# A change to a kernel

A Trainium2 kernel in raw Bass. Each change is traced through the code before it is run; then its result is given, and at the end why.

## The inputs

From the reference program:

~~~python
kernel_name = 'mk_adj_ffn_d1_adj_r2_925aa3'
_drawn_inputs = setup_inputs
def setup_inputs(seed: int=0):
    np.random.seed(seed)
    _w = jnp.asarray
    def _rec_inputs():
        import jax
        import jax.numpy as jnp
        _gk = jax.random.key(seed)
        x = -0.0003929 + 0.9999 * jax.random.normal(jax.random.fold_in(_gk, 1), (64, 128, 256), jnp.float32)
        _a = jax.random.bernoulli(jax.random.fold_in(_gk, 2), 0.0625, (128, 128))
        _a = jnp.logical_or(_a, jnp.swapaxes(_a, -1, -2))
        _a = jnp.logical_or(_a, jnp.eye(128, dtype=bool))
        _af = _a.astype(jnp.float32)
        _af = _af * jax.random.uniform(jax.random.fold_in(_gk, 3), (128, 128), jnp.float32, 0.05, 1)
        adj = _af
        return (x, adj)
    x, adj = _rec_inputs()
    def _L0_gnn_setup():
        import jax, jax.numpy as jnp
        import numpy as np
        B, N, F_IN, F_OUT = (16, 1024, 256, 256)
        key = jax.random.key(seed)
        k1, k2, k3 = jax.random.split(key, 3)
        x = jax.random.normal(k1, (B, N, F_IN), dtype=jnp.float32)
        adj = jax.random.uniform(k2, (N, N), dtype=jnp.float32)
        bound = np.sqrt(6.0 / F_OUT)
        weight = jax.random.uniform(k3, (F_IN, F_OUT), dtype=jnp.float32, minval=-bound, maxval=bound)
        bias = jnp.zeros((F_OUT,), dtype=jnp.float32)
        return {'x': x, 'adj': adj, 'weight': weight, 'bias': bias}
    _L0_gnn_all = _L0_gnn_setup()
    _L0_gnn_in = {k: v for k, v in _L0_gnn_all.items() if k in ('weight', 'bias')}
    del _L0_gnn_all
    def _L0_ffn_setup():
        import jax, jax.numpy as jnp
        import numpy as np
        D_MODEL = 256
        NUM_EXPERTS = 8
        TOP_K = 2
        FFN_MULT = 2
        HIDDEN = FFN_MULT * D_MODEL
        BATCH, SEQ = (4, 1024)
        key = jax.random.key(seed)
        k_x, k_g, k_bg, k_w1, k_w3, k_w2 = jax.random.split(key, 6)
        sd = 1.0 / np.sqrt(D_MODEL).astype(np.float32)
        sh = 1.0 / np.sqrt(HIDDEN).astype(np.float32)
        return {'x': jax.random.normal(k_x, (BATCH, SEQ, D_MODEL), dtype=jnp.float32), 'Wg': jax.random.normal(k_g, (D_MODEL, NUM_EXPERTS), dtype=jnp.float32) * sd, 'bg': jax.random.normal(k_bg, (NUM_EXPERTS,), dtype=jnp.float32) * 0.01, 'W1': jax.random.normal(k_w1, (NUM_EXPERTS, D_MODEL, HIDDEN), dtype=jnp.float32) * sd, 'W3': jax.random.normal(k_w3, (NUM_EXPERTS, D_MODEL, HIDDEN), dtype=jnp.float32) * sd, 'W2': jax.random.normal(k_w2, (NUM_EXPERTS, HIDDEN, D_MODEL), dtype=jnp.float32) * sh}
    _L0_ffn_all = _L0_ffn_setup()
    _L0_ffn_in = {k: v for k, v in _L0_ffn_all.items() if k in ('Wg', 'bg', 'W1', 'W3', 'W2')}
    del _L0_ffn_all
    return {'x': x, 'adj': adj, 'L0_gnn_weight': _L0_gnn_in['weight'], 'L0_gnn_bias': _L0_gnn_in['bias'], 'L0_ffn_Wg': _L0_ffn_in['Wg'], 'L0_ffn_bg': _L0_ffn_in['bg'], 'L0_ffn_W1': _L0_ffn_in['W1'], 'L0_ffn_W3': _L0_ffn_in['W3'], 'L0_ffn_W2': _L0_ffn_in['W2']}
def setup_inputs(seed=0):
    import zlib
    import numpy as np
    out = dict(_drawn_inputs(seed))
    spreads = {'L0_gnn_bias': (0.0, 0.1)}
    factors = {}
    for name, (base, spread) in spreads.items():
        noise = np.random.default_rng([zlib.crc32(name.encode()), seed]).standard_normal(out[name].shape)
        drawn = base * np.exp(spread * noise) if base else spread * noise
        out[name] = jnp.asarray(drawn.astype(out[name].dtype))
    for name, factor in factors.items():
        out[name] = (out[name] * factor).astype(out[name].dtype)
    return out
~~~

## The kernel

This version passes the check below. Parts that the changes do not touch are left out, as marked.

~~~python
from contextlib import ExitStack
import concourse.bass as bass
from concourse import mybir
ALU = mybir.AluOpType
ACT = mybir.ActivationFunctionType
F32 = mybir.dt.float32
F16 = mybir.dt.float16
BF16 = mybir.dt.bfloat16
I32 = mybir.dt.int32
U32 = mybir.dt.uint32
AX_X = mybir.AxisListType.X
P = 128
EPS = 1e-5
class Steps:
    def __init__(self, engine, semaphore):
        self.engine, self.semaphore, self.at, self.done = engine, semaphore, 0, 0
    def mark(self, instruction):
        instruction.then_inc(self.semaphore, 1)
        self.done += 1
    def wait(self):
        self.engine.wait_ge(self.semaphore, self.at + self.done)
    def link(self, instruction):
        self.mark(instruction)
        self.wait()
    def restart(self, at):
        self.at, self.done = at, 0
def build(nc, x, adj, gnn_w, gnn_b, wg, bg, w1, w3, w2, out):
    B, N, D = x.shape
    E, _, HID = w1.shape
    T = B * N
    TOP = 2
    assert N == P and D == 2 * P and HID == 4 * P and T % (4 * P) == 0
    KC = D // P
    HC = HID // P
    G = 4
    NG = T // (G * P)
    TILE = 2 * P
    NT = T * TOP // TILE + E - 1
    NTP = NT + 1
    REGION = T + TILE
    ROW = D + 8
    TOKEN, MARGIN, FIRST = D, D + 1, D + 2
    PIECE = KC * HID
    SLOT = 3 * PIECE
    PER_GROUP = G * P * TOP // TILE
    LEAD = 7
    ROUTED = LEAD - 1
    EARLY = ROUTED * PER_GROUP - (E - 1)
    PER_STEP = 2
    SQUARES, CUTS = 4, 4
    PAIR = 2
    FIRST_CUT = SQUARES
    assert HC * D == PIECE and PAIR * SQUARES == E and PAIR * CUTS == E and FIRST_CUT + CUTS == LEAD + 1
    INTERLEAVED = PER_STEP * (NG - 2 - LEAD)
    assert (NG - LEAD) % 2 == 1 and INTERLEAVED < EARLY and (NT - EARLY) % 2 == 0
    DVE_PIECES = 5
    LOW_MADE = {0: DVE_PIECES - 1, 1: DVE_PIECES, 3: DVE_PIECES + 1, 4: DVE_PIECES + 2, 5: DVE_PIECES + 3}
    X_SCALE = 2.0 ** 11
    DVE_LINKS = {"cut": 36, "tiles": 36}
    ROUTER = 4
    DOWN = (5, 7)
    TURN = 6
    SUM = 7
    tokens_in = x.rearrange("b n d -> (b n) d")
    routed = nc.dram_tensor("routed", (E * REGION + TILE, ROW), F32).ap()
    with ExitStack() as ctx:
        def sb(name, shape, dt):
            return ctx.enter_context(nc.sbuf_tensor(name, shape, dt))
        def sem(name):
            return ctx.enter_context(nc.semaphore(name))
        bank = [ctx.enter_context(nc.psum_tensor(f"bank{i}", [P, 512], F32)) for i in range(8)]
        ident32 = sb("ident32", [P, P], F32)
        ident16 = sb("ident16", [P, P], F16)
        before = sb("before", [P, P], BF16)
# ... lines 75 to 162 left out
        tanh = sb("tanh", [P, 2, 2], F32)
        gate = sb("gate", [P, 2, 2], F32)
        adj_loaded = sem("adj_loaded")
        bias_loaded = sem("bias_loaded")
# ... lines 167 to 226 left out
        w_low_pool = sem("w_low_pool")
        w_scaled_pool = sem("w_scaled_pool")
        counts_ready = sem("counts_ready")
        pad_at_ready = sem("pad_at_ready")
        tiles_ready = sem("tiles_ready")
        x_turned = sem("x_turned")
        xt_ready = sem("xt_ready")
        own_ready = sem("own_ready")
        gate_ready = sem("gate_ready")
        scale_step = sem("scale_step")
        table_step = sem("table_step")
        sum_taken = sem("sum_taken")
        margin_ready = sem("margin_ready")
        tanh_ready = sem("tanh_ready")
        up_ready = sem("up_ready")
        silu_ready = sem("silu_ready")
        hid_ready = sem("hid_ready")
        hid_high = sem("hid_high")
        hid_low = sem("hid_low")
        down_ready = sem("down_ready")
        y_ready = sem("y_ready")
        def phase1_steps(engine, step, between, steps=None):
            def pairs(n0, n1, kind):
                base = steps.at + steps.done if steps is not None else 0
                with engine.Fori(0, (n1 - n0) // 2) as i:
                    for k in range(2):
                        if steps is not None:
                            steps.restart(i * (2 * DVE_LINKS[kind]) + (base + k * DVE_LINKS[kind]))
                        step(i * 2 + (n0 + k), (n0 + k) % 2, kind)
                        assert steps is None or steps.done == DVE_LINKS[kind], (kind, steps.done)
                if steps is not None:
                    steps.restart(base + (n1 - n0) * DVE_LINKS[kind])
            for n in range(SQUARES):
                step(n, n % 2, "squares")
            step(SQUARES, SQUARES % 2, "scales")
            pairs(FIRST_CUT + 1, LEAD, "cut")
            step(LEAD, LEAD % 2, "cut")
            between()
            step(LEAD + 1, (LEAD + 1) % 2, "tiles")
            step(LEAD + 2, (LEAD + 2) % 2, "tiles")
            pairs(LEAD + 3, NG - 2, "tiles")
            step(NG - 2, (NG - 2) % 2, "tiles")
            step(NG - 1, (NG - 1) % 2, "last")
            step(NG, NG % 2, "end")
        def early(n, par, k):
            return (n - (LEAD + 1)) * PER_STEP + k, ((par - (LEAD + 1)) * PER_STEP + k) % 2
        def tiles_after(engine, tile, after={}):
            for i in range(INTERLEAVED, EARLY):
                tile(i, i % 2)
                if i in after:
                    after[i]()
            with engine.Fori(0, (NT - EARLY) // 2 - 1) as i:
                for k in range(2):
                    tile(i * 2 + (EARLY + k), (EARLY + k) % 2)
            tile(NT - 2, (NT - 2) % 2)
            tile(NT - 1, (NT - 1) % 2)
        def is_first(n, k=1):
            return isinstance(n, int) and n < k
        block = ctx.enter_context(nc.Block())
        @block.sync
        def _(sp):
            sp.dma_start(adj_sb[:, :], adj).then_inc(adj_loaded, 16)
            sp.dma_start(bias_row[:, 0, :], gnn_b.rearrange("(a d) -> a d", a=1)).then_inc(bias_loaded, 16)
            sp.dma_start(xg[:, 0, :, :], tokens_in[0:G * P, :].rearrange("(t p) d -> p t d", p=P)
                         ).then_inc(x_loaded[0], 16)
            sp.dma_start(gw_sb[:, :, :], gnn_w.rearrange("(c p) d -> p c d", p=P)).then_inc(gnn_loaded, 16)
            sp.dma_start(wg_sb[:, :, :], wg.rearrange("(c p) e -> p c e", p=P)).then_inc(router_loaded, 16)
            sp.dma_start(bg_sb[:, :], bg.partition_broadcast(P)).then_inc(router_loaded, 16)
            sp.dma_start(xg[:, 1, :, :], tokens_in[G * P:2 * G * P, :].rearrange("(t p) d -> p t d", p=P)
                         ).then_inc(x_loaded[1], 16)
            def load_weights(n):
                for e in range(n * PAIR, (n + 1) * PAIR):
                    for j, (w, c) in enumerate(((w1, KC), (w3, KC), (w2, HC))):
                        at = (e + 1) * SLOT + j * PIECE
                        sp.dma_start(weights[:, at:at + PIECE].rearrange("p (c h) -> p c h", c=c),
                                     w[e].rearrange("(c p) h -> p c h", p=P)).then_inc(w_loaded[n], 16)
            sp.wait_ge(bias_cut_ready, 1)
            for j in range(3):
                sp.dma_start(bias3[j:j + 1, :], bias_cut[:, j, :]).then_inc(bias_moved, 16)
            load_weights(0)
            def load_tile(i, par):
                if not is_first(i, 2):
                    sp.wait_ge(x_turned, i - 1)
                    sp.wait_ge(margin_ready, i - 1)
                at = sp.value_load(tile_row[0:1, bass.ds(i, 1)], min_val=0, max_val=E * REGION)
                sp.dma_start(xr[:, par, :, :],
                             routed[bass.ds(at, TILE), :].rearrange("(c p) w -> p c w", p=P)
                             ).then_inc(rows_loaded[par], 16)
            def step(n, par, kind):
                if kind != "end":
                    sp.wait_ge(h1_done, (n + 1) * G)
                    sp.dma_start(out[bass.ds(n * (G * P), G * P), :].rearrange("(t p) d -> p t d", p=P),
                                 h1[:, par, :, :]).then_inc(h1_stored[par], 16)
                    if not (isinstance(n, int) and n + 2 >= NG):
                        sp.dma_start(xg[:, par, :, :], tokens_in[bass.ds((n + 2) * (G * P), G * P), :].rearrange(
                            "(t p) d -> p t d", p=P)).then_inc(x_loaded[par], 16)
                if kind == "squares" and n + 1 < SQUARES:
                    load_weights(n + 1)
                if kind == "tiles":
# ... lines 326 to 328 left out
            def first_tiles():
                sp.wait_ge(tiles_ready, 1)
                for par in range(2):
                    sp.wait_ge(scattered[par], 16 * TOP * G * ((ROUTED + 1 - par) // 2))
                load_tile(0, 0)
                load_tile(1, 1)
# ... lines 335 to 346 left out
            sp.wait_ge(tiles_ready, 2)
            with sp.Fori(0, (NT - EARLY) // 2) as i:
                for k in range(2):
                    load_tile(i * 2 + (EARLY + k), (EARLY + k) % 2)
        @block.gpsimd
        def _(pool):
            steps = Steps(pool, pool_step)
            nc.gpsimd.memset(ident32[:, :], 0.0)
            nc.gpsimd.memset(ident16[:, :], 0.0)
# ... lines 356 to 375 left out
            nc.gpsimd.iota(pad_rows[:, :, TOKEN].bitcast(I32), pattern=[[P, 2]], base=T,
                           channel_multiplier=1).then_inc(consts_ready, 1)
            pool.wait_ge(consts_ready, 1)
            pool.dma_start(routed[E * REGION:E * REGION + TILE, :].rearrange("(c p) w -> p c w", p=P),
                           pad_rows[:, :, :]).then_inc(blank_stored, 16)
            pool.dma_start(out[T:T + TILE, :].rearrange("(c p) d -> p c d", p=P),
                           pad_rows[:, :, 0:D]).then_inc(dump_stored, 16)
            def low_parts(n, par):
                for t in range(G):
                    pool.wait_ge(high_ready, n * G + t + 1)
                    nc.gpsimd.tensor_tensor(rows16[:, par, t, D:2 * D], xn2[:, par, t, :], rows16[:, par, t, 0:D],
                                            ALU.subtract).then_inc(low_ready, 1)
            def scatter(n, par):
                pool.wait_ge(low_ready, (n + 1) * G)
                pool.wait_ge(places_ready, n + 1)
                pool.sem_inc(pool_passed)
                for t in range(G):
                    for k in range(TOP):
                        pool.indirect_dma_start(
                            routed, bass.IndirectOffsetOnAxis(ap=slot_index[:, par, k, t:t + 1], axis=0),
                            rows[:, par, t, :], None).then_inc(scattered[par], 16)
            def low_weights(n):
                e = (n - FIRST_CUT) * PAIR + 1
                piece = weights[:, bass.ds((e + 1) * SLOT + 2 * PIECE, PIECE)]
                pool.wait_ge(w_high, (n - FIRST_CUT + 1) * 3 * PAIR)
                pool.sem_inc(pool_passed)
                nc.gpsimd.tensor_tensor(piece, piece, w_scale[:, 0:1].to_broadcast([P, PIECE]), ALU.mult
                                        ).then_inc(w_scaled_pool, 1)
                pool.wait_ge(w_scaled_pool, n - FIRST_CUT + 1)
                pool.sem_inc(pool_passed)
                nc.gpsimd.tensor_tensor(halves[:, bass.ds(e * (2 * SLOT) + 5 * PIECE, PIECE)], piece,
                                        halves[:, bass.ds(e * (2 * SLOT) + 4 * PIECE, PIECE)], ALU.subtract
                                        ).then_inc(w_low_pool, 1)
            def add(i, par):
                pool.wait_ge(y_ready, i + 1)
                if not is_first(i):
                    pool.wait_ge(y_added, i * 32)
                pool.sem_inc(pool_passed)
                for c in range(2):
                    pool.indirect_dma_start(
                        out, bass.IndirectOffsetOnAxis(ap=target[:, par, c:c + 1], axis=0),
                        y[:, par, c, :], None, compute_op=ALU.add).then_inc(y_added, 16)
            def step(n, par, kind):
                if kind == "tiles":
                    low_parts(n - 1, 1 - par)
                    if is_first(n, LEAD + 2):
                        scatter(n - 2, par)
                    else:
                        i, tile_par = early(n, par, 0)
                        add(i - 1, 1 - tile_par)
                    scatter(n - 1, 1 - par)
                    add(*early(n, par, 0))
                    return
                if kind == "last":
                    low_parts(n - 1, 1 - par)
                    return
                if kind == "end":
                    low_parts(n - 1, 1 - par)
                    scatter(n - 2, par)
                    scatter(n - 1, 1 - par)
                    add(INTERLEAVED - 1, (INTERLEAVED - 1) % 2)
                    return
                if not is_first(n):
                    low_parts(n - 1, 1 - par)
# ... lines 440 to 443 left out
            def stored(groups):
                pool.wait_ge(dump_stored, 16)
                for par in range(2):
                    pool.wait_ge(h1_stored[par], 16 * groups // 2)
            phase1_steps(pool, step, lambda: stored(ROUTED))
            tiles_after(pool, add, {EARLY - 1: lambda: stored(NG)})
            pool.wait_ge(y_added, NT * 32)
        @block.scalar
        def _(act):
            act.wait_ge(degree_sum, 1)
            nc.scalar.activation(degree[:, 2:3], degree[:, 1:2], ACT.Sqrt).then_inc(degree_root, 1)
            def root(n, which, ready, done):
                act.wait_ge(ready, n + 1)
                nc.scalar.activation(std[:, which, :], mean_var[:, which, :, 1], ACT.Sqrt).then_inc(done, 1)
            def normalise1(n, par, tiles=range(G)):
                act.wait_ge(norm1_ready, n + 1)
                for t in tiles:
                    nc.scalar.activation(xn[:, par, t, :], xg[:, par, t, :], ACT.Identity,
                                         bias=shift[:, 0, t:t + 1], scale=inv_std[:, 0, t:t + 1]
                                         ).then_inc(xn_ready, 1)
            def turn_x(i, par):
                act.wait_ge(x_turned, i + 1)
                nc.scalar.copy(xt[:, par, :, :, :].rearrange("p a c s -> p (a c s)"),
                               bank[TURN][:, :].bitcast(F16)).then_inc(xt_ready, 1)
            def tile(i, par, turn_next=True, between=lambda hc: None):
                def high(hc):
                    act.wait_ge(hid_ready, i * HC + hc + 1)
                    nc.scalar.copy(hh[:, par, 0, hc, :], hid[:, hc, :]).then_inc(hid_high, 1)
                if not is_first(i, 2):
                    act.wait_ge(down_ready, i - 1)
                for hc in range(HC):
                    act.wait_ge(up_ready, i * HC + hc + 1)
                    if not (is_first(i) and hc < 2):
                        act.wait_ge(hid_ready, i * HC + hc - 1)
                    nc.scalar.activation(silu[:, hc % 2, :], bank[hc][:, 0:TILE], ACT.Silu,
                                         scale=silu_scale[:, 0:1]).then_inc(silu_ready, 1)
                    if hc >= 1:
                        high(hc - 1)
                    between(hc)
                high(HC - 1)
                if turn_next and not (isinstance(i, int) and i == NT - 1):
                    turn_x(i + 1, 1 - par)
                act.wait_ge(margin_ready, i + 1)
                nc.scalar.activation(tanh[:, par, :], margin[:, par, :], ACT.Tanh, scale=0.5).then_inc(tanh_ready, 1)
            def load_silu(times):
                if not is_first(times):
                    act.wait_ge(silu_loaded, times)
                nc.scalar.activation(silu_of_one[:, :], ones[:, 0:1], ACT.Silu).then_inc(silu_loaded, 1)
            def take_z(n, t):
                act.wait_ge(z_ready, n * G + t + 1)
                if not (is_first(n) and t < 2):
                    act.wait_ge(gnn_ready, n * G + t - 1)
                nc.scalar.copy(zt[:, t % 2, :], bank[t % 2][:, 0:D]).then_inc(zt_ready, 1)
            def take_rows(n, half):
                act.wait_ge(rows_turned, 2 * n + half + 1)
                if not is_first(n):
                    act.wait_ge(logits_ready, 2 * n)
                nc.scalar.copy(rows_t[:, half, :, :, :, :].rearrange("p t a c n -> p (t a c n)"),
                               bank[half][:, :].bitcast(F16)).then_inc(rows_taken[half], 1)
            def normalise2(n, par, tiles=range(G)):
                act.wait_ge(norm2_ready, n + 1)
                if not is_first(n, 2):
                    act.wait_ge(low_ready, (n - 1) * G)
                for t in tiles:
                    nc.scalar.activation(xn2[:, par, t, :], h1[:, par, t, :], ACT.Identity,
                                         bias=shift[:, 1, t:t + 1], scale=inv_std[:, 1, t:t + 1]
                                         ).then_inc(xn2_ready, 1)
            def high_parts(n, par, tiles=range(G)):
                if not is_first(n, 2):
                    act.wait_ge(scattered[par], (n - par) * (8 * TOP * G))
                for t in tiles:
                    act.wait_ge(xn2_ready, n * G + t + 1)
                    nc.scalar.copy(rows16[:, par, t, 0:D], xn2[:, par, t, :]).then_inc(high_ready, 1)
            def square_weights(n, pieces):
                if not pieces:
                    return
                act.wait_ge(w_loaded[n], 48 * PAIR)
                if n >= 1:
                    act.wait_ge(squares_summed, n)
                for k, j in pieces:
                    at = (n * PAIR + k + 1) * SLOT + j * PIECE
                    nc.scalar.activation(squares[:, k, j * PIECE:(j + 1) * PIECE], weights[:, at:at + PIECE],
                                         ACT.Square).then_inc(squares_act, 1)
            def cut_weights(n, pieces):
                for piece in pieces:
                    e, j = (n - FIRST_CUT) * PAIR + piece // 3, piece % 3
                    if piece != 2:
                        act.wait_ge(w_low, (n - FIRST_CUT) * DVE_PIECES + LOW_MADE[piece])
                    elif not is_first(n, FIRST_CUT + 1):
                        act.wait_ge(w_low_pool, n - FIRST_CUT)
                    nc.scalar.activation(halves[:, bass.ds(e * (2 * SLOT) + j * 2 * PIECE, PIECE)],
                                         weights[:, bass.ds((e + 1) * SLOT + j * PIECE, PIECE)],
                                         ACT.Identity, scale=w_scale[:, 0:1]).then_inc(w_high, 1)
# ... lines 537 to 539 left out
            def lead_step(n, par, kind):
                def cut(*pieces):
                    if kind in ("scales", "cut"):
                        cut_weights(n, pieces)
                def square(of, *pieces):
                    if kind == of and n >= 1:
                        square_weights(n - 1, pieces)
                take_z(n, 0)
# ... lines 548 to 579 left out
            def step(n, par, kind):
                if kind == "last":
                    take_z(n, 0)
                    take_z(n, 1)
# ... lines 584 to 598 left out
                elif kind == "tiles":
                    def fill(hc):
                        if hc == 0:
                            high_parts(n - 1, 1 - par, range(2))
                        elif hc < HC - 1:
                            if not is_first(n, LEAD + 2):
                                normalise2(n - 1, 1 - par, [hc + 1])
                            high_parts(n - 1, 1 - par, [hc + 1])
# ... lines 607 to 620 left out
                    tile(*early(n, par, 1), False, lambda hc: normalise1(n + 1, 1 - par, [hc]))
                else:
                    lead_step(n, par, kind)
            phase1_steps(act, step, lambda: None)
            tiles_after(act, tile)
        @block.vector
        def _(dve):
# ... lines 628 to 647 left out
            dve.wait_ge(adj_turned, 1)
            nc.vector.tensor_scalar(adj_t[:, :], bank[TURN][:, 0:P], degree[:, 1:2], None, ALU.mult
                                    ).then_inc(setup_ready, 1)
            def stats_of(which, ready):
                for t in range(G):
                    mark(nc.vector.bn_aggr(mean_var[:, which, t, :], stats[:, which, t, :]))
                steps.wait()
                nc.vector.tensor_scalar(mean_var[:, which, :, 1], mean_var[:, which, :, 1], EPS, None, ALU.add
                                        ).then_inc(ready, 1)
            def statistics1(n, par):
                dve.wait_ge(x_loaded[par], ((n - par) * 8) + 16)
                for t in range(G):
                    mark(nc.vector.bn_stats(stats[:, 0, t, :], xg[:, par, t, :]))
                steps.wait()
                dve.sem_inc(dve_passed)
                stats_of(0, stats1_ready)
            def inverse(n, which, std_ready, ready, scale):
                dve.wait_ge(std_ready, n + 1)
                link(nc.vector.reciprocal(inv_std[:, which, :], std[:, which, :]))
                if scale != 1.0:
                    link(nc.vector.tensor_scalar(inv_std[:, which, :], inv_std[:, which, :], scale, None, ALU.mult))
                nc.vector.scalar_tensor_tensor(shift[:, which, :], mean_var[:, which, :, 0], -1.0,
                                               inv_std[:, which, :], ALU.mult, ALU.mult).then_inc(ready, 1)
            def residual(n, par, tiles=range(G)):
                if not is_first(n, 2):
                    dve.wait_ge(h1_stored[par], (n - par) * 8)
                for t in tiles:
                    dve.wait_ge(gnn_ready, n * G + t + 1)
                    nc.vector.tensor_tensor(h1[:, par, t, :], bank[2 + t % 2][:, 0:D], xg[:, par, t, :], ALU.add
                                            ).then_inc(h1_done, 1)
                    if t >= 1:
                        dve.wait_ge(h1_done, n * G + t)
                        mark(nc.vector.bn_stats(stats[:, 1, t - 1, :], h1[:, par, t - 1, :]))
                if G - 1 not in tiles:
                    return
                dve.wait_ge(h1_done, n * G + G)
                mark(nc.vector.bn_stats(stats[:, 1, G - 1, :], h1[:, par, G - 1, :]))
# ... lines 685 to 687 left out
            def take_rows(n):
                dve.wait_ge(rows_turned, 2 * n + 2)
                if not is_first(n):
                    dve.wait_ge(logits_ready, 2 * n)
                nc.vector.tensor_copy(rows_t[:, 1, :, :, :, :].rearrange("p t a c n -> p (t a c n)"),
                                      bank[1][:, :].bitcast(F16)).then_inc(rows_taken[1], 1)
            def route(n, par):
                dve.wait_ge(logits_ready, 2 * (n + 1))
                nc.vector.scalar_tensor_tensor(
                    logits[:, :, :], bank[ROUTER][:, 0:G * E].rearrange("p (t e) -> p t e", t=G), logit_scale[:, 0:1],
                    bg_sb[:, :].unsqueeze(1).to_broadcast([P, G, E]), ALU.mult, ALU.add).then_inc(logits_taken, 1)
                dve.wait_ge(logits_taken, n + 1)
# ... lines 700 to 728 left out
            def places(n, par):
                dve.wait_ge(before_ready, n + 1)
                link(nc.vector.tensor_tensor(place[:, :, :],
                                             bank[ROUTER][:, 0:G * E].rearrange("p (t e) -> p t e", t=G),
                                             region_of[:, :].unsqueeze(1).to_broadcast([P, G, E]), ALU.add))
                for k in range(TOP):
                    mark(nc.vector.tensor_tensor(place_of[:, k, :, :], onehot[:, k, :, :], place[:, :, :], ALU.mult))
                steps.wait()
                link(nc.vector.tensor_reduce(slot_of[:, :, :], place_of[:, :, :, :], AX_X, ALU.add))
                nc.vector.tensor_copy(slot_index[:, par, :, :], slot_of[:, :, :]).then_inc(places_ready, 1)
            def wg_largest():
                dve.wait_ge(wg_summed, 1)
                nc.vector.tensor_reduce(wg_norm[:, 0:1], bank[ROUTER][:, 0:KC * E], AX_X, ALU.max
                                        ).then_inc(wg_max_taken, 1)
                dve.wait_ge(wg_max_taken, 1)
                nc.vector.tensor_scalar(wg_norm[:, 1:2], wg_norm[:, 0:1], 1.05, 2.0 ** -60, ALU.mult, ALU.max
                                        ).then_inc(wg_norm_ready, 1)
            def powers(one, root, low, inverse_of_low):
                one.link(nc.vector.tensor_scalar(low.bitcast(I32), root.bitcast(I32), 0x7F800000, None,
                                                 ALU.bitwise_and))
                one.link(nc.vector.tensor_scalar(inverse_of_low.bitcast(I32), low.bitcast(I32), 0x7F800000, None,
                                                 ALU.bitwise_xor))
# ... lines 751 to 772 left out
            def low_weights(n, pieces):
                for piece in pieces:
                    e, j = (n - FIRST_CUT) * PAIR + piece // 3, piece % 3
                    dve.wait_ge(w_high, e * 3 + (j + 1))
                    nc.vector.scalar_tensor_tensor(
                        halves[:, bass.ds(e * (2 * SLOT) + (2 * j + 1) * PIECE, PIECE)],
                        weights[:, bass.ds((e + 1) * SLOT + j * PIECE, PIECE)], w_scale[:, 0:1],
                        halves[:, bass.ds(e * (2 * SLOT) + 2 * j * PIECE, PIECE)], ALU.mult, ALU.subtract
                    ).then_inc(w_low, 1)
            table = Steps(dve, table_step)
            def shared_out(c0, c1, number):
                n = c1 - c0
                table.link(nc.vector.tensor_tensor(upto[:, :, :], up_to[:, :, :],
                                                   number[:, :].unsqueeze(1).to_broadcast([P, E, E]), ALU.mult))
                table.link(nc.vector.tensor_reduce(ends[:, :], upto[:, :, :], AX_X, ALU.add))
                table.link(nc.vector.tensor_tensor(
                    past[:, 0:n, :], tile_no[:, 0:n].unsqueeze(2).to_broadcast([P, n, E]),
                    ends[:, :].unsqueeze(1).to_broadcast([P, n, E]), ALU.is_ge))
# ... lines 791 to 806 left out
            def counted(times, dst, rounding):
                dve.wait_ge(counts_ready, times)
                table.link(nc.vector.tensor_copy(count[:, :], bank[ROUTER if times == 2 else SUM][:, 0:E]))
                if times == 2:
                    table.link(nc.vector.tensor_tensor(expert_tmp[:, 0, :], count[:, :], region_of[:, :], ALU.add))
                    nc.vector.tensor_copy(pad_at[:, :], expert_tmp[:, 0, :]).then_inc(pad_at_ready, 1)
                table.link(nc.vector.tensor_scalar(count_i[:, 0, :], count[:, :], float(rounding), None, ALU.add))
                table.link(nc.vector.tensor_scalar(count_i[:, 1, :], count_i[:, 0, :], TILE.bit_length() - 1, None,
                                                   ALU.logical_shift_right))
                table.link(nc.vector.tensor_copy(dst[:, :], count_i[:, 1, :]))
            def early_table():
                counted(1, full, 0)
                shared_out(0, EARLY, full)
                located(0, EARLY, full, 0.0)
                table.mark(nc.vector.memset(first[:, E:E + 1], 0.0))
                table.link(nc.vector.tensor_tensor(expert_tmp[:, 0, :], full[:, :], ends[:, :], ALU.subtract))
                table.link(nc.vector.tensor_scalar(expert_tmp[:, 1, :], expert_tmp[:, 0, :], float(EARLY), 0.0,
                                                   ALU.add, ALU.max))
                table.link(nc.vector.tensor_tensor(first[:, 0:E], expert_tmp[:, 1, :], full[:, :], ALU.min))
            def late_table():
                counted(2, whole, TILE - 1)
                table.mark(nc.vector.tensor_tensor(left[:, :], whole[:, :], first[:, 0:E], ALU.subtract))
                table.link(nc.vector.tensor_tensor(coef[:, :], whole[:, :], first[:, 1:E + 1], ALU.subtract))
                shared_out(EARLY, NT, left)
            def read_meta(i, par):
                dve.wait_ge(rows_loaded[par], (i - par) * 8 + 16)
                if not is_first(i, 2):
                    dve.wait_ge(y_added, (i - 1) * 32)
                nc.vector.tensor_copy(target[:, par, :], xr[:, par, :, TOKEN].bitcast(I32))
                nc.vector.tensor_scalar(own[:, par, :], xr[:, par, :, FIRST], tile_expert[:, bass.ds(i, 1)], 2.0,
                                        ALU.is_equal, ALU.mult).then_inc(own_ready, 1)
                dve.wait_ge(own_ready, i + 1)
                nc.vector.scalar_tensor_tensor(margin[:, par, :], own[:, par, :], 1.0, xr[:, par, :, MARGIN],
                                               ALU.subtract, ALU.mult).then_inc(margin_ready, 1)
            def tile(i, par, midway=lambda: None, before_y=lambda: None):
                def low(hc):
                    dve.wait_ge(hid_high, i * HC + hc + 1)
                    nc.vector.tensor_tensor(hh[:, par, 1, hc, :], hid[:, hc, :], hh[:, par, 0, hc, :],
                                            ALU.subtract).then_inc(hid_low, 1)
                for hc in range(HC):
                    if hc == 2:
                        midway()
                    if hc == HC - 1:
                        read_meta(i, par)
                    dve.wait_ge(silu_ready, i * HC + hc + 1)
                    if not is_first(i):
                        dve.wait_ge(hid_low, (i - 1) * HC + hc + 1)
                    nc.vector.scalar_tensor_tensor(hid[:, hc, :], bank[hc][:, TILE:2 * TILE], up_scale[:, 0:1],
                                                   silu[:, hc % 2, :], ALU.mult, ALU.mult).then_inc(hid_ready, 1)
                    if hc >= 1:
                        low(hc - 1)
                low(HC - 1)
                before_y()
                if not is_first(i):
                    scale_y(i - 1, 1 - par)
                dve.wait_ge(tanh_ready, i + 1)
                nc.vector.tensor_scalar(gate[:, par, :], tanh[:, par, :], 1.0, y_scale[:, 0:1], ALU.add, ALU.mult
                                        ).then_inc(gate_ready, 1)
            def scale_y(i, par):
                dve.wait_ge(gate_ready, i + 1)
                dve.wait_ge(down_ready, i + 1)
                for c in range(2):
                    last = nc.vector.tensor_scalar(y[:, par, c, :], bank[DOWN[par]][:, c * D:(c + 1) * D],
                                                   gate[:, par, c:c + 1], None, ALU.mult)
                last.then_inc(y_ready, 1)
            dve.wait_ge(consts_ready, 1)
            statistics1(0, 0)
            inverse(0, 0, std1_ready, norm1_ready, 1.0)
            def lead_step(n, par, kind):
                def low(*pieces):
                    if kind in ("scales", "cut"):
                        low_weights(n, pieces)
                def square(k):
                    if kind not in ("squares", "scales") or n == 0:
                        return
                    dve.wait_ge(w_loaded[n - 1], 48 * PAIR)
                    if n >= 2:
                        dve.wait_ge(squares_summed, n - 1)
                    end = ((n - 1) * PAIR + k + 2) * SLOT
                    piece = weights[:, end - PIECE:end]
                    nc.vector.tensor_tensor(squares[:, k, SLOT - PIECE:SLOT], piece, piece, ALU.mult
                                            ).then_inc(squares_dve, 1)
                statistics1(n + 1, 1 - par)
                if not is_first(n, 2):
                    route(n - 2, par)
                inverse(n + 1, 0, std1_ready, norm1_ready, 1.0)
# ... lines 893 to 904 left out
                if kind == "scales":
                    dve.wait_ge(squares_summed, SQUARES)
                    nc.vector.tensor_reduce(norm[:, 0:1], bank[SUM][:, :], AX_X, ALU.max).then_inc(sum_taken, 1)
                    dve.wait_ge(sum_taken, 1)
                    nc.vector.tensor_scalar(norm[:, 1:2], norm[:, 0:1], 1.05, 2.0 ** -60, ALU.mult, ALU.max
                                            ).then_inc(norm_ready, 1)
                else:
                    square(1)
                if is_first(n):
                    cut_router()
                else:
                    take_rows(n - 1)
                if kind == "scales":
# ... lines 918 to 920 left out
            def step(n, par, kind):
                if kind == "last":
                    inverse(n - 1, 1, std2_ready, norm2_ready, X_SCALE)
                    residual(n, par)
# ... lines 925 to 931 left out
                elif kind == "tiles":
# ... lines 933 to 942 left out
                    tile(*early(n, par, 1), midway=lambda: places(n - 1, 1 - par))
                else:
                    lead_step(n, par, kind)
            def table_and_route():
                early_table()
                route(LEAD - 1, (LEAD - 1) % 2)
            def last_places():
                places(NG - 1, (NG - 1) % 2)
            def tile_or_first(i, par):
                tile(i, par, midway=last_places if is_first(i, INTERLEAVED + 1) else lambda: None)
            phase1_steps(dve, step, table_and_route, steps)
            tiles_after(dve, tile_or_first, {
                INTERLEAVED: late_table,
                INTERLEAVED + 1: lambda: located(EARLY, NT, coef, first[:, 0:1])})
            scale_y(NT - 1, (NT - 1) % 2)
        @block.tensor
        def _(pe):
            pe.wait_ge(consts_ready, 1)
            pe.wait_ge(adj_half, 1)
            nc.tensor.transpose(bank[TURN][:, 0:P], adj_sb[:, :], ident32[:, :]).then_inc(adj_turned, 1)
            pe.wait_ge(wg_squared, 1)
            nc.tensor.matmul(bank[ROUTER][:, 0:KC * E], ones[:, :], wg_squares[:, :, :].rearrange("p c e -> p (c e)"),
                             start=True, stop=True).then_inc(wg_summed, 1)
            pe.wait_ge(setup_ready, 1)
            def z(n, par, t):
                pe.wait_ge(xn_ready, n * G + t + 1)
                for c in range(KC):
                    mm = nc.tensor.matmul(bank[t % 2][:, c * P:(c + 1) * P], xn[:, par, t, c * P:(c + 1) * P],
                                          adj_t[:, :], start=True, stop=True)
                mm.then_inc(z_ready, 1)
            def gnn(n, t):
                pe.wait_ge(zt_ready, n * G + t + 1)
                if not (is_first(n) and t < 2):
                    pe.wait_ge(h1_done, n * G + t - 1)
                if is_first(n) and t == 0:
                    pe.wait_ge(gnn_loaded, 16)
                    pe.wait_ge(bias_moved, 48)
                o = bank[2 + t % 2][:, 0:D]
                nc.tensor.matmul(o, ones[0:3, :], bias3[:, :], start=True, stop=False)
                for c in range(KC):
                    mm = nc.tensor.matmul(o, zt[:, t % 2, c * P:(c + 1) * P], gw_sb[:, c, :],
                                          start=False, stop=(c == KC - 1))
                mm.then_inc(gnn_ready, 1)
            def turn_rows(n, par, half):
                pe.wait_ge(low_ready, n * G + 2 * half + 2)
                o = bank[half][:, :].bitcast(F16)
                for t in range(2):
                    for part in range(2):
                        for c in range(KC):
                            at = ((t * 2 + part) * KC + c) * P
                            mm = nc.tensor.transpose(o[:, at:at + P], rows16[:, par, 2 * half + t,
                                                                             part * D + c * P:part * D + (c + 1) * P],
                                                     ident16[:, :])
                mm.then_inc(rows_turned, 1)
            def router(n, half):
                pe.wait_ge(rows_taken[half], n + 1)
                if half == 0:
                    if is_first(n):
                        pe.wait_ge(wg_ready, 1)
                    else:
                        pe.wait_ge(places_ready, n)
                for t in range(2):
                    at = (2 * half + t) * E
                    terms = [(c, a, b) for c in range(KC) for a, b in ((0, 0), (0, 1), (1, 0))]
                    for j, (c, a, b) in enumerate(terms):
                        mm = nc.tensor.matmul(bank[ROUTER][:, at:at + E], rows_t[:, half, t, a, c, :], wg16[:, b, c, :],
                                              start=(j == 0), stop=(j == len(terms) - 1))
                mm.then_inc(logits_ready, 1)
            def picks_before(n, par):
                pe.wait_ge(picks_ready, n + 1)
                o = bank[ROUTER]
                nc.tensor.matmul(o[:, 0:G * E], before[:, :], picks[:, :, :].rearrange("p t e -> p (t e)"),
                                 start=True, stop=False)
                for t in range(G - 1):
                    nc.tensor.matmul(o[:, (t + 1) * E:G * E], ones[:, :],
                                     picks[:, t, :].unsqueeze(1).to_broadcast([P, G - 1 - t, E]),
                                     start=False, stop=False)
                nc.tensor.matmul(o[:, 0:G * E], ones[:, :], running[:, par, :].unsqueeze(1).to_broadcast([P, G, E]),
                                 start=False, stop=True).then_inc(before_ready, 1)
            def sum_squares(n):
                for k in range(PAIR):
                    pe.wait_ge(squares_act, (n * PAIR + k + 1) * 2)
                    pe.wait_ge(squares_dve, n * PAIR + k + 1)
                    for j in range(SLOT // 512):
                        mm = nc.tensor.matmul(bank[SUM][:, :], ones[:, :], squares[:, k, j * 512:(j + 1) * 512],
                                              start=(n == 0 and k == 0 and j == 0),
                                              stop=(n == SQUARES - 1 and k == PAIR - 1 and j == SLOT // 512 - 1))
                mm.then_inc(squares_summed, 1)
            def counts(groups, in_bank):
                pe.wait_ge(running_ready, groups)
                pe.wait_ge(places_ready, groups)
                nc.tensor.matmul(bank[in_bank][:, 0:E], ones[:, :], running[:, groups % 2, :], start=True, stop=True
                                 ).then_inc(counts_ready, 1)
            def turn_x(i, par):
                pe.wait_ge(rows_loaded[par], (i - par) * 8 + 16)
                if not is_first(i):
                    pe.wait_ge(xt_ready, i)
                o = bank[TURN][:, :].bitcast(F16)
                for c in range(2):
                    for part in range(2):
                        for k in range(KC):
                            at = (part * KC + k) * TILE + c * P
                            mm = nc.tensor.transpose(o[:, at:at + P],
                                                     xr16[:, par, c, part * D + k * P:part * D + (k + 1) * P],
                                                     ident16[:, :])
                mm.then_inc(x_turned, 1)
            def weights_of(i):
                return pe.value_load(tile_weights[0:1, bass.ds(i, 1)], min_val=0, max_val=(E - 1) * 2 * SLOT)
            def down(i, par):
                w = weights_of(i)
                pe.wait_ge(hid_low, (i + 1) * HC)
                if not is_first(i, 2):
                    pe.wait_ge(y_ready, i - 1)
                for c in range(2):
                    terms = [(hc, a, b) for hc in range(HC) for a, b in ((0, 0), (0, 1), (1, 0))]
                    for j, (hc, a, b) in enumerate(terms):
                        mm = nc.tensor.matmul(bank[DOWN[par]][:, c * D:(c + 1) * D],
                                              hh[:, par, a, hc, c * P:(c + 1) * P],
                                              halves[:, bass.ds(w + ((4 + b) * PIECE + hc * D), D)],
                                              start=(j == 0), stop=(j == len(terms) - 1))
                mm.then_inc(down_ready, 1)
            def tile(i, par, w=None, turn_next=True, h1_taken=None, midway=lambda: None):
                if w is None:
                    w = weights_of(i)
                pe.wait_ge(xt_ready, i + 1)
                for hc in range(HC):
                    if not is_first(i):
                        pe.wait_ge(hid_ready, (i - 1) * HC + hc + 1)
                    if hc == 2:
                        midway()
                    if hc == 2 and h1_taken is not None:
                        pe.wait_ge(h1_done, h1_taken)
                    for side in range(2):
                        terms = [(k, a, b) for k in range(KC) for a, b in ((0, 0), (0, 1), (1, 0))]
                        for j, (k, a, b) in enumerate(terms):
                            mm = nc.tensor.matmul(
                                bank[hc][:, side * TILE:(side + 1) * TILE],
                                halves[:, bass.ds(w + ((2 * side + a) * PIECE + k * HID + hc * P), P)],
                                xt[:, par, b, k, :], start=(j == 0), stop=(j == len(terms) - 1))
                    mm.then_inc(up_ready, 1)
                if turn_next and not (isinstance(i, int) and i == NT - 1):
                    turn_x(i + 1, 1 - par)
                if not is_first(i):
                    down(i - 1, 1 - par)
            def finish(n, par, before_router=lambda: None):
                turn_rows(n, par, 0)
                turn_rows(n, par, 1)
                before_router()
                router(n, 0)
                router(n, 1)
            def banks_free(i):
                pe.wait_ge(hid_ready, (i + 1) * HC)
            def gnn_products(n, par, before_gnn=lambda t: None):
                z(n, par, 0)
                for t in range(G):
                    if t + 1 < G:
                        z(n, par, t + 1)
                    before_gnn(t)
                    gnn(n, t)
            def step(n, par, kind):
                if kind == "end":
                    finish(n - 1, 1 - par, lambda: turn_x(INTERLEAVED, INTERLEAVED % 2))
                elif kind == "last":
                    gnn_products(n, par, lambda t: banks_free(INTERLEAVED - 1) if t == 0 else None)
                    finish(n - 1, 1 - par)
                    picks_before(n - 1, 1 - par)
                elif kind == "tiles":
                    a, a_par = early(n, par, 0)
                    b, b_par = early(n, par, 1)
                    w = None if is_first(n, LEAD + 2) else weights_of(a)
                    def before_gnn(t):
                        if t == 0 and not is_first(n, LEAD + 2):
                            turn_x(a, a_par)
                            banks_free(a - 1)
                        if t == 2 and is_first(n, LEAD + 2):
                            picks_before(n - 2, par)
                    gnn_products(n, par, before_gnn)
# ... lines 1120 to 1129 left out
                    pe.wait_ge(hid_ready, b * HC + 2)
                else:
                    def before_gnn(t):
                        if t == 0 and kind in ("squares", "scales") and n >= 2:
                            sum_squares(n - 2)
                        if t == 2 and not is_first(n, 2):
                            picks_before(n - 2, par)
                    gnn_products(n, par, before_gnn)
# ... lines 1138 to 1141 left out
            def last_picks():
                picks_before(NG - 1, (NG - 1) % 2)
            def tile_or_first(i, par):
                tile(i, par, midway=last_picks if is_first(i, INTERLEAVED + 1) else lambda: None)
            phase1_steps(pe, step, lambda: counts(ROUTED, SUM))
            tiles_after(pe, tile_or_first, {
                INTERLEAVED: lambda: counts(NG, ROUTER),
                EARLY - 1: lambda: pe.wait_ge(tiles_ready, 2)})
            down(NT - 1, (NT - 1) % 2)
_INS = ["x", "adj", "L0_gnn_weight", "L0_gnn_bias", "L0_ffn_Wg", "L0_ffn_bg", "L0_ffn_W1", "L0_ffn_W3", "L0_ffn_W2"]
PAD_ROWS = 2 * P
def kernel(**inputs):
# ... lines 1154 to 1159 left out
    for name in _INS:
        a = _np.ascontiguousarray(inputs[name])
        arrays[f"in_{name}_dram"] = a
        args.append(nc.dram_tensor(f"in_{name}_dram", a.shape, _mybir.dt.from_np(a.dtype), kind="ExternalInput").ap())
    b, n, d = inputs["x"].shape
    out = nc.dram_tensor("out_0_dram", (b * n + PAD_ROWS, d), F32, kind="ExternalOutput").ap()
    build(nc, *args, out)
    r = _run(nc, [arrays], core_ids=[0])
    return r.results[0]["out_0_dram"][:b * n].reshape(b, n, d)
~~~

## The check

Each version is built for the chip and then run in the instruction-level simulator with its race detector on. The run must end, and the outputs must be finite and agree with the reference within bounds. A version can fail by a data race, a semaphore race, a deadlock, NaN or inf, wrong values, a read of memory that it has not written, or a refusal by the build. The simulator fills memory that was never written with NaN and refuses most reads of bytes that still belong to an earlier tile.

## Change 1, to the kernel above

~~~diff
--- before.py
+++ after.py
@@ -245,6 +245,8 @@
         hid_low = sem("hid_low")
         down_ready = sem("down_ready")
         y_ready = sem("y_ready")
+        half_down = sem("half_down")
+        half_y = sem("half_y")
         def phase1_steps(engine, step, between, steps=None):
             def pairs(n0, n1, kind):
                 base = steps.at + steps.done if steps is not None else 0
@@ -282,6 +284,8 @@
             tile(NT - 1, (NT - 1) % 2)
         def is_first(n, k=1):
             return isinstance(n, int) and n < k
+        def is_last(i):
+            return isinstance(i, int) and i == NT - 1
         block = ctx.enter_context(nc.Block())
         @block.sync
         def _(sp):
@@ -407,11 +411,16 @@
                                         halves[:, bass.ds(e * (2 * SLOT) + 4 * PIECE, PIECE)], ALU.subtract
                                         ).then_inc(w_low_pool, 1)
             def add(i, par):
-                pool.wait_ge(y_ready, i + 1)
+                if is_last(i):
+                    pool.wait_ge(half_y, 1)
+                else:
+                    pool.wait_ge(y_ready, i + 1)
                 if not is_first(i):
                     pool.wait_ge(y_added, i * 32)
                 pool.sem_inc(pool_passed)
                 for c in range(2):
+                    if is_last(i) and c == 1:
+                        pool.wait_ge(y_ready, i + 1)
                     pool.indirect_dma_start(
                         out, bass.IndirectOffsetOnAxis(ap=target[:, par, c:c + 1], axis=0),
                         y[:, par, c, :], None, compute_op=ALU.add).then_inc(y_added, 16)
@@ -481,7 +490,7 @@
                         high(hc - 1)
                     between(hc)
                 high(HC - 1)
-                if turn_next and not (isinstance(i, int) and i == NT - 1):
+                if turn_next and not is_last(i):
                     turn_x(i + 1, 1 - par)
                 act.wait_ge(margin_ready, i + 1)
                 nc.scalar.activation(tanh[:, par, :], margin[:, par, :], ACT.Tanh, scale=0.5).then_inc(tanh_ready, 1)
@@ -864,11 +873,18 @@
                                         ).then_inc(gate_ready, 1)
             def scale_y(i, par):
                 dve.wait_ge(gate_ready, i + 1)
-                dve.wait_ge(down_ready, i + 1)
+                if is_last(i):
+                    dve.wait_ge(half_down, 1)
+                else:
+                    dve.wait_ge(down_ready, i + 1)
                 for c in range(2):
-                    last = nc.vector.tensor_scalar(y[:, par, c, :], bank[DOWN[par]][:, c * D:(c + 1) * D],
-                                                   gate[:, par, c:c + 1], None, ALU.mult)
-                last.then_inc(y_ready, 1)
+                    if is_last(i) and c == 1:
+                        dve.wait_ge(down_ready, i + 1)
+                    scaled = nc.vector.tensor_scalar(y[:, par, c, :], bank[DOWN[par]][:, c * D:(c + 1) * D],
+                                                     gate[:, par, c:c + 1], None, ALU.mult)
+                    if is_last(i) and c == 0:
+                        scaled.then_inc(half_y, 1)
+                scaled.then_inc(y_ready, 1)
             dve.wait_ge(consts_ready, 1)
             statistics1(0, 0)
             inverse(0, 0, std1_ready, norm1_ready, 1.0)
@@ -1060,6 +1076,8 @@
                                               hh[:, par, a, hc, c * P:(c + 1) * P],
                                               halves[:, bass.ds(w + ((4 + b) * PIECE + hc * D), D)],
                                               start=(j == 0), stop=(j == len(terms) - 1))
+                    if is_last(i) and c == 0:
+                        mm.then_inc(half_down, 1)
                 mm.then_inc(down_ready, 1)
             def tile(i, par, w=None, turn_next=True, h1_taken=None, midway=lambda: None):
                 if w is None:
@@ -1080,7 +1098,7 @@
                                 halves[:, bass.ds(w + ((2 * side + a) * PIECE + k * HID + hc * P), P)],
                                 xt[:, par, b, k, :], start=(j == 0), stop=(j == len(terms) - 1))
                     mm.then_inc(up_ready, 1)
-                if turn_next and not (isinstance(i, int) and i == NT - 1):
+                if turn_next and not is_last(i):
                     turn_x(i + 1, 1 - par)
                 if not is_first(i):
                     down(i - 1, 1 - par)
~~~

### Trace

1. The diff, hunk by hunk.
- Hunk 1 declares two semaphores, `half_down` and `half_y`.
- Hunk 2 adds `is_last(i)`, true for the Python int `NT - 1`.
- Hunk 3, Pool `add`: the last tile waits `half_y >= 1` at the head and `y_ready >= i + 1` before `c == 1`. It touches `y`, `target`, `out`, `y_added`.
- Hunk 4, ScalarE `tile`: the inline test becomes `is_last(i)`.
- Hunk 5, VectorE `scale_y`: the last tile waits `half_down >= 1` at the head and `down_ready >= i + 1` before `c == 1`; the `c == 0` instruction increments `half_y`. It touches `bank[DOWN[par]]`, `gate`, `y`.
- Hunk 6, TensorE `down`: the last matmul of `c == 0` on the last tile increments `half_down`.
- Hunk 7, TensorE `tile`: the inline test becomes `is_last(i)`.

2. Constants. B = 64, N = 128, D = 256, E = 8, HID = 512. T = 8192, TILE = 256, NT = 8192·2/256 + 8 − 1 = 71, so the last tile is i = 70 with par = 0. NG = 16, PER_GROUP = 4, ROUTED = 6, EARLY = 24 − 7 = 17, INTERLEAVED = 2·(16 − 2 − 7) = 14. NT − EARLY = 54 is even, which agrees with the assert. In `tiles_after`, i = 14..16 are static, the `Fori` runs 26 trips over tiles 17..68, then `tile(69, 1)` and `tile(70, 0)` are static. `DOWN = (5, 7)`, so tile 70 uses `bank[5]`, declared `[P, 512]` F32: 2048 bytes per partition.

3. Where is `is_last` true? Inside the `Fori`, `i * 2 + (EARLY + k)` is a register expression, so `isinstance(i, int)` is false and the old path is emitted. For first trips (i = 0, 1) and the middle tile 16 the int differs from 70. On TensorE, `tile(70)` calls `down(69, 1)`, the old path, and the closing `down(NT - 1, (NT - 1) % 2)` takes the new one. On VectorE `tile(70)` calls `scale_y(69, 1)`, and the closing `scale_y(NT - 1, ...)` is new. On Pool `tiles_after(pool, add, ...)` ends in `add(70, 0)`. Each new branch is emitted once. Hunks 4 and 7 substitute an identical expression, so `turn_x(71, ...)` stays skipped on both engines.

4. Semaphore counts and the build. `half_down` gets one increment, from matmul j = 11 of the `c == 0` group (HC = 4, three terms each, 12 matmuls). `half_y` gets one, from the `c == 0` `tensor_scalar`. Each has one waiter, at 1, so only one increment can meet each wait. Does an instruction now carry two increments? After the loop `mm` is the last matmul of `c == 1` and `scaled` is the `c == 1` instruction, so `down_ready` and `y_ready` sit on different instructions from the half signals and still reach 71. The declarations left out (lines 167 to 226) hold at most some 60 lines, and the total with two more names stays below the 256 on the core, of which some are reserved. No operand, dtype or shape changes.

5. Can the new waits form a cycle? `down(70)` waits `hid_low >= 71·4 = 284` and `y_ready >= 69`. VectorE issues `low(3)` of tile 70 and `scale_y(68)` before the closing `scale_y(70)`, so both are met without it. The 24 matmuls then have no wait between them: `half_down` becomes 1, later `down_ready` becomes 71. VectorE waits `gate_ready >= 71` (its own previous instruction), `half_down >= 1`, then `down_ready >= 71`. Pool waits `half_y >= 1`, `y_added >= 2240`, then `y_ready >= 71`, and finally `y_added >= 71·32 = 2272`. Every wait points at a producer that does not depend on the waiter.

6. The PSUM access in `down(70, 0)` and `scale_y(70, 0)`. TensorE writes `bank[DOWN[par]][:, c * D:(c + 1) * D]`: columns 0..255 of `bank[5]` for `c == 0` (bytes 0..1023), columns 256..511 for `c == 1` (bytes 1024..2047). The stationary operand `hh[:, par, a, hc, c * P:(c + 1) * P]` has 128 columns, so both groups write partitions 0..127, all four quadrants. VectorE reads `bank[DOWN[par]][:, c * D:(c + 1) * D]` on all 128 partitions.
Before the change, `dve.wait_ge(down_ready, i + 1)` stood ahead of both reads, and `down_ready` rose on the last of the 24 matmuls. Now the `c == 0` read waits only on `dve.wait_ge(half_down, 1)`, met after matmul 12.
Is the read ordered against matmuls 13 to 24? TensorE has no wait between the groups: nothing in `down` waits on `half_y`, and its `y_ready >= 69` concerns tile 68. On VectorE the `down_ready >= 71` wait comes after the `c == 0` read. So the read of columns 0..255 and the twelve writes to columns 256..511 have no order, in one bank and the same quadrants.

7. Do the disjoint columns excuse it? The Trainium skill, "PSUM — Partial Sum Buffer", states that two engines on one bank and quadrant at once raise `PSUM_COLLISION`, whether they touch the same bytes or disjoint columns, that a colliding reader mostly gets wrong data, and that guarding must be by bank and quadrant, not by address. The allowance it gives for reading in mid-accumulation is for a synchronised read, which this is not. The data itself is complete: `half_down` rides on the group's last matmul, and the same page says matmuls complete in program order and that the `start=True` of `c == 1` clears written-bits, not data. The fault is therefore the bank conflict, a TensorE write against a VectorE read of `bank[5]`.

8. The SBUF side in `add(70, 0)`. The `c == 0` DMA reads `y[:, 0, 0, :]`, written by the instruction that increments `half_y`; that wait orders them. The `c == 1` DMA reads `y[:, 0, 1, :]` after `y_ready >= 71`. The concurrent VectorE write of `y[:, 0, 1, :]` covers other bytes than the first DMA reads. The earlier readers of `y[:, 0]`, the DMAs of tile 68, are finished by `dve.wait_ge(y_added, (i - 1) * 32)` in `read_meta(70)`, value 2208, which counts tiles 0..68.
`target[:, 0, :]` is written in `read_meta(70)` by a copy with no increment of its own. The chain behind it runs `own_ready`, `margin_ready`, `tanh_ready`, `gate_ready >= 71`, and that last wait still heads `scale_y`, ahead of the instruction that raises `half_y`.

9. The accumulating DMAs into `out`. `pool.wait_ge(y_added, i * 32)` is kept, 2240 for tile 70, so all of tile 69's adds have landed before either DMA. The two DMAs of tile 70 use different columns of `target`, and the added wait between them only delays the second.

10. Weighing. The build should accept the version, each new semaphore has one increment and one wait, and no cycle appears. The SBUF and DRAM accesses are ordered by `half_y`, `y_ready` and `y_added`. The one fault is in steps 6 and 7: on the last tile VectorE reads `bank[5][:, 0:256]` after `half_down` while TensorE may still write `bank[5][:, 256:512]`. The missing order exists on every schedule, since no semaphore links the two. Wrong values would only be a consequence on the chip. The forecast is a failure by a PSUM bank conflict at tile 70.

Verdict before the run: it fails with a data race (chance of passing: 10 in 100).

### Result

The version failed with a data race.

~~~text
PsumBankConflict: PSUM bank conflict (core 0): DVE READ(bank5) and the earlier PE WRITE(bank5) both use PSUM bank 5, partitions 0-31, and nothing orders them: the earlier instruction is PE instruction #6772 and engine DVE is only synchronized with PE instructions through #6760.
Prior Instruction I-12291 :  PE Matmult out=[dt.float32@bank5_set+256:[[512, 128], [1, 256]]] in=[dt.float16@weights_set:R[PE_tmp_12269][[55296, 128], [1, 256]], dt.float16@shared_set+3968:[[6144, 128], [1, 128]]] start_tensor_calc=False stop_tensor_calc=True tile_size=(128, 128) tile_position=(0, 0)  update:S[down_ready]++1
Current Instruction I-4968 : DVE TensorScalarPtr wait:S[half_down]>=1 out=[dt.float32@y_set:[[1024, 128], [1, 256]]] in=[dt.float32@bank5_set:[[512, 128], [1, 256]], dt.float32@gate_set:[[4, 128], [1, 1]]] op0=AluOpType.mult reverse0=False op1=AluOpType.bypass reverse1=False apply_transpose=False is_tensor_scalar_addr=False is_scalar_tensor_tensor=False is_tensor_tensor_scan=False negate_second_output=False  update:S[half_y]++1
~~~

## Trying a fix

Steps 6 and 7 found this fault: I-4968 is the `c == 0` read behind `half_down`, whose increment is on PE #6760, and I-12291 is #6772, the twelfth matmul of `c == 1`, writing `bank5_set+256`. The last tile's second half needs another free bank.

~~~diff
--- before.py
+++ after.py
@@ -287,4 +287,6 @@
         def is_last(i):
             return isinstance(i, int) and i == NT - 1
+        def down_bank(i, par, c):
+            return bank[TURN if is_last(i) and c == 1 else DOWN[par]]
         block = ctx.enter_context(nc.Block())
         @block.sync
@@ -881,5 +883,5 @@
                     if is_last(i) and c == 1:
                         dve.wait_ge(down_ready, i + 1)
-                    scaled = nc.vector.tensor_scalar(y[:, par, c, :], bank[DOWN[par]][:, c * D:(c + 1) * D],
+                    scaled = nc.vector.tensor_scalar(y[:, par, c, :], down_bank(i, par, c)[:, c * D:(c + 1) * D],
                                                      gate[:, par, c:c + 1], None, ALU.mult)
                     if is_last(i) and c == 0:
@@ -1073,5 +1075,5 @@
                     terms = [(hc, a, b) for hc in range(HC) for a, b in ((0, 0), (0, 1), (1, 0))]
                     for j, (hc, a, b) in enumerate(terms):
-                        mm = nc.tensor.matmul(bank[DOWN[par]][:, c * D:(c + 1) * D],
+                        mm = nc.tensor.matmul(down_bank(i, par, c)[:, c * D:(c + 1) * D],
                                               hh[:, par, a, hc, c * P:(c + 1) * P],
                                               halves[:, bass.ds(w + ((4 + b) * PIECE + hc * D), D)],
~~~

After `half_down`, TensorE no longer touches bank 5; the second half goes to `bank[TURN]`, bank 6. Its last reader, `turn_x(70)` on ScalarE, is finished by `xt_ready >= 71` in TensorE's `tile(70)`, and `turn_x(71)` is skipped. VectorE reads bank 6 behind `down_ready >= 71`. No count or allocation changes. The remaining risk is a fault in Pool's split DMAs that the first stop hid; step 8 makes it small. Chance of passing: 93 in 100.

The patched version passed the check.

The run confirms that the split passes once the last tile's `c == 1` half is in bank 6, and shows no fault in Pool's split DMAs; the patched version was not run on a chip. The patch cures the fault. It adds no wait and keeps the early `c == 0` scale and add beside the remaining matmuls. No other printed place needs mending, since `is_last` holds only for the closing tile.

## Why change 1 failed

The rule comes from the Trainium skill, "PSUM — Partial Sum Buffer": two engines must be kept apart by bank and quadrant, even on disjoint columns. In the original kernel `dve.wait_ge(down_ready, i + 1)` stood ahead of both reads.

A chip could be harmed too: by that page, overlapping accesses raise `PSUM_COLLISION` and mostly return wrong data to the reader (not run).

The trace in hindsight. The forecast was right. Step 6 decided it, and step 7 supplied the rule that rules out the disjoint columns as an excuse. Step 4 rested on left-out declarations for the semaphore total; the run reaching the simulator settles that the build accepts it. The trace named no second fault, and none showed. The patched version keeps the waits of steps 5, 8 and 9 unchanged, and its pass agrees with what those steps found.

To carry over. When a change signals a reader after part of a matmul sequence, check which PSUM bank and quadrants the remaining matmuls write: a read of other columns in the same bank and quadrant is still a conflict when nothing orders it against those matmuls.
